# Causal attention with layer norm and a routed mixture of experts

A Trainium2 kernel in raw Bass for eight cores, and a series of changes to it. Each change is traced through the code, then its result is given.

Each core owns eight row tiles; TensorE forms scores and values per head, VectorE takes maxima and adds the outputs into `stream`, and the normalised rows go to `xt` and `d_x1`. Routing gives every expert a token list, from which Pool gathers rows with `fetch_rows`; TensorE transposes them, and VectorE and ScalarE copy the result into `xt`. Per expert, eleven `m1` steps with `silu` and `mul` fill the `hcol` blocks, and `m2` runs four column groups of eight tiles, which VectorE (even n) and ScalarE (odd n) copy into `yslot`. The sync engine stores these to `d_y`, and during the next expert Pool gathers them back with `fetch_y` and VectorE adds them with `combine`; the last expert is added by `add_half`. Counting semaphores such as `s_m2ev`, `s_y`, `s_cb` and `s_comb` order the engines and the reuse of buffers.

## The inputs

The reference program's inputs, by name, type and shape, before any split over the cores:

~~~text
L0_attn_x: float32 [4, 2048, 2048]
L0_ffn_gate_w: float32 [16, 2048]
L0_ffn_w13: float32 [16, 2816, 2048]
L0_ffn_w2: float32 [16, 2048, 1408]
L0_ffn_sw13: float32 [5632, 2048]
L0_ffn_sw2: float32 [2048, 2816]
~~~

## The kernel

This version passes the check below. Parts that the changes do not touch are left out, as marked.

~~~python
import numpy as np
import ml_dtypes
import concourse.bass as bass
import concourse.mybir as mybir
from concourse import bacc
from concourse.bass_utils import run_bass_kernel_spmd
F32 = mybir.dt.float32
BF16 = mybir.dt.bfloat16
I32 = mybir.dt.int32
I16 = mybir.dt.int16
U32 = mybir.dt.uint32
U8 = mybir.dt.uint8
AF = mybir.ActivationFunctionType
ALU = mybir.AluOpType
AX = mybir.AxisListType
B = 4
L = 2048
H = 2048
NH = 16
NT = 8
NE = 16
IC = 11
SCALE = 1.0 / float(np.sqrt(128.0))
CBIG = 1.0e30
CAP = 1024
TORD = [0, 4, 1, 5, 2, 6, 3, 7]
N_LIST = [16, 14, 12, 10, 8, 6, 4, 2]
SEQ = [0, 7, 1, 6, 2, 5, 3, 4]
STEPS = 8 * NH
LAG = 6
VW = 130
PRE = [(e, 6) for e in range(14)]
PRE_AT = [0, 1, 3, 4, 6, 7, 9, 11, 12, 14, 15, 17, 18, 20]
JORD = [x for i in range(11) for x in (i, 11 + i)]
SJORD = [x for i in range(22) for x in (i, 22 + i)]
def build_program(nc):
    d_xmy = nc.dram_tensor("xmy", [1024, H], F32, kind="ExternalInput").ap()
    d_xv = nc.dram_tensor("xv", [NH, 128, L], F32, kind="ExternalInput").ap()
    d_xk = nc.dram_tensor("xk", [NH, 128, L], F32, kind="ExternalInput").ap()
    d_w13 = nc.dram_tensor("w13t", [NE, 11, 128, 4096], F32, kind="ExternalInput").ap()
    d_sw13 = nc.dram_tensor("sw13t", [22, 128, 4096], F32, kind="ExternalInput").ap()
    d_w2 = nc.dram_tensor("w2t", [NE, 4, 128, IC * 512], F32, kind="ExternalInput").ap()
    d_sw2 = nc.dram_tensor("sw2t", [8, 128, IC * 512], F32, kind="ExternalInput").ap()
    d_gw = nc.dram_tensor("gwt", [16, 128, 16], F32, kind="ExternalInput").ap()
    d_id = nc.dram_tensor("identb", [128, 128], BF16, kind="ExternalInput").ap()
    d_mask = nc.dram_tensor("maskb", [128, 256], BF16, kind="ExternalInput").ap()
    d_one = nc.dram_tensor("onesb", [128, 128], BF16, kind="ExternalInput").ap()
    d_lts = nc.dram_tensor("ltsm", [128, 128], BF16, kind="ExternalInput").ap()
    d_gcon = nc.dram_tensor("gcon", [128, 48], F32, kind="ExternalInput").ap()
    d_tokid = nc.dram_tensor("tokid", [128, 8], I32, kind="ExternalInput").ap()
    d_out = nc.dram_tensor("out", [1024, H], F32, kind="ExternalOutput").ap()
    d_x1 = nc.dram_tensor("x1rows", [1024, H], BF16, kind="Internal").ap()
    d_list = nc.dram_tensor("toklist", [128 * 128, 1], I32, kind="Internal").ap()
    d_ybase = nc.dram_tensor("ybase", [128, NE * 32], F32, kind="ExternalInput").ap()
    d_y = nc.dram_tensor("yrows", [CAP, H], BF16, kind="Internal").ap()
    d_pre = nc.dram_tensor("w13bf", [len(PRE), 128, 4096], BF16, kind="Internal").ap()
    d_yaddr = nc.dram_tensor("yaddr", [1, NE * 32], I32, kind="Internal").ap()
    y_bytes = d_y.bitcast(U8).rearrange("r c -> (r c)")
    from contextlib import ExitStack
    with ExitStack() as ctx:
        def sb(name, cols, dt):
            return ctx.enter_context(nc.sbuf_tensor(name, [128, cols], dt))
        def sem(name):
            return ctx.enter_context(nc.semaphore(name))
        stream = sb("stream", NT * H, F32)
# ... lines 66 to 78 left out
        nreg = sb("nreg", NE * 10, I16)
        gcon = sb("gconb", 48, F32)
        tokid = sb("tokidb", 8, I32)
        stv = sb("stat", 96, F32)
        ps_big = ctx.enter_context(nc.psum_tensor("pb_big", [128, 2048], F32))
        ps_small = ctx.enter_context(nc.psum_tensor("pb_small", [128, 1024], F32))
        pbth = [ctx.enter_context(nc.psum_tensor(f"pbt{i}", [128, 1024], BF16)) for i in "AB"]
# ... lines 86 to 88 left out
        s_xin = [sem(f"s_xin{i}") for i in range(NT)]
        s_const = sem("s_const")
        s_constc = sem("s_constc")
        s_gw = sem("s_gw")
        s_kin = [sem(f"s_kin{i}") for i in range(2)]
        s_vin = [sem(f"s_vin{i}") for i in range(2)]
        s_kcast = sem("s_kcast")
        s_vcast = sem("s_vcast")
        s_w13 = [sem(f"s_w13{i}") for i in "abcd"]
        s_pre = [sem(f"s_pre{i}") for i in range(7)]
        s_w2 = [sem(f"s_w2{i}") for i in "ab"]
        s_out = sem("s_out")
        s_qk = sem("s_qk")
        s_max = sem("s_max")
        s_exp = sem("s_exp")
        s_pt = [sem(f"s_pt{i}") for i in range(10)]
        s_pv = sem("s_pv")
        s_pvev = sem("s_pvev")
        s_xt = sem("s_xt")
# ... lines 108 to 114 left out
        s_gmx = sem("s_gmx")
        s_gexp = sem("s_gexp")
        s_msk = sem("s_msk")
        s_pos = sem("s_pos")
        s_idx = sem("s_idx")
        s_fill = sem("s_fill")
        s_filled = sem("s_filled")
        s_ids = sem("s_ids")
        s_list = sem("s_list")
        s_xr = [sem(f"s_xr{i}") for i in range(4)]
        s_tr = [sem("s_tr0"), sem("s_tr1")]
        s_trev = [sem("s_trev0"), sem("s_trev1")]
        s_m1g = sem("s_m1g")
        s_m1u = sem("s_m1u")
        s_silu = sem("s_silu")
        s_mul = sem("s_mul")
        s_m2 = sem("s_m2")
        s_m2ev = [sem("s_m2ev0"), sem("s_m2ev1")]
        s_y = [sem(f"s_y{i}") for i in range(8)]
        s_cb = [sem(f"s_cb{i}") for i in range(3)]
        s_cbz = sem("s_cbz")
        s_tail = [sem(f"s_tail{i}") for i in range(8)]
        s_half = [sem(f"s_half{i}") for i in range(2)]
        s_nb = sem("s_nb")
        s_lnb = sem("s_lnb")
        s_addr = sem("s_addr")
        s_yz = sem("s_yz")
        s_zero = sem("s_zero")
        s_addrd = sem("s_addrd")
        s_comb = sem("s_comb")
        def ar(off, n):
            return arena[:, off:off + n]
        VB = [xt[:, 2080 * i:2080 * i + 16 * VW] for i in range(3)]
        KTB = [ar(15360 + 2048 * i, 2048) for i in range(2)]
        KIN = [wbufs[i][:].bitcast(F32) for i in range(2)]
        VIN = [wbufs[2 + i][:].bitcast(F32) for i in range(2)]
        IDT, ONE = idb[:], oneb[:]
        def units(i):
            ncols = N_LIST[SEQ[i % 8]] * 128
            return [(0, 1024), (1024, ncols)] if i % 2 == 0 else [(0, ncols)]
        def unit_no(i, u):
            return 3 * (i // 2) + (u if i % 2 == 0 else 2)
        def s_psum(i):
            return ps_big if i % 2 == 0 else ps_small
        def p_buf(i):
            r = i // 2 % 3
            return xt[:, 6240 + 2048 * r:8288 + 2048 * r] if i % 2 == 0 else xt[:, 12384 + 1024 * r:13408 + 1024 * r]
        def pt_buf(i):
            r = i // 2 % 5
            return ar(2048 * r, 2048) if i % 2 == 0 else ar(10240 + 1024 * r, 1024)
        def pt_use(i):
            return 16 * (i // 10 + 1)
        def o_psum(i):
            return pbth[i % 2][:].bitcast(F32)
        def junk(n):
            return ar(16384, H) if n == 0 else sgs[0][:].bitcast(BF16)
        XR0, CB0, H0 = 0, 8192, 14336
        GWS = ar(H0 + 11008, 256)
        def scratch(off, cols):
            return ar(H0 + 4096 + 2 * off, 2 * cols).bitcast(F32)
        def st_tile(tt):
            return stream[:, tt * H:(tt + 1) * H]
        def x1r(tt):
            return ar(tt * H, H) if tt < 7 else wsbufs[1][:, 0:H]
        def xrow(t):
            return ar(XR0 + (t % 4) * H, H)
        def yslot(i):
            return ar(CB0 + i * 512, 512)
        def cbuf(t):
            return ar(CB0 + (t % 3) * H, H)
        def hcol(k, half):
            return ar(H0 + k * 1024 + half * 512, 512)
        def m1_no(e, k):
            return 22 + e * 11 + k
        def m2_bank(n):
            return pbs[n % 6][:, 0:512]
        def turn_after(g, i):
            return 3 * g + i if i < 3 and 3 * g + i < 8 else None
        def m2_no(e, g, i):
            return 64 + e * 32 + g * 8 + i
        def xr_use(e, t):
            return 2 * e + t // 4 + 1
        def cb_use(e, t):
            return (8 * e + t) // 3 + 1
        cidx2 = maskb[:, 0:32].bitcast(I32)
        def tail_slot(half, t):
            return ar(XR0 + t * 1024, 1024) if half == 0 else ar(H0 + t * 1024, 1024)
        def cslot(e, t):
            return (8 * e + t) % 3
        with nc.Block() as block:
            @block.sync
            def _(E):
                def load_k(h):
                    if h >= 2:
                        E.wait_ge(s_kcast, h - 1)
                    E.dma_start(out=KIN[h % 2], in_=d_xk[h]).then_inc(s_kin[h % 2], 16)
                def load_v(h):
                    if h >= 2:
                        E.wait_ge(s_vcast, h - 1)
                    E.dma_start(out=VIN[h % 2], in_=d_xv[h]).then_inc(s_vin[h % 2], 16)
# ... lines 215 to 218 left out
                for i in range(STEPS):
                    h, idx = divmod(i, 8)
                    ncols = N_LIST[SEQ[idx]] * 128
                    if idx == 2 and h + 2 < NH:
                        load_k(h + 2)
                        load_v(h + 2)
# ... lines 225 to 236 left out
                    E.wait_ge(s_cast, idx + 1)
                    E.dma_start_transpose(
                        out=xt[:].rearrange("p (hc t) -> p hc t", hc=16)[:, :, tt * 128:(tt + 1) * 128],
                        in_=x1r(tt)).then_inc(s_xt, 16)
                for tt in SEQ:
                    E.dma_start(out=d_x1[tt * 128:(tt + 1) * 128, :], in_=x1r(tt)).then_inc(s_x1, 16)
                E.wait_ge(s_addr, 1)
                E.dma_start(out=d_yaddr, in_=scratch(1280, 512)[0:1, :].bitcast(I32)).then_inc(s_addrd, 16)
                E.wait_ge(s_zero, 1)
                for a in range(CAP // 128):
                    E.dma_start(out=d_y[a * 128:(a + 1) * 128, :], in_=xrow(3)).then_inc(s_yz, 16)
                E.wait_ge(s_ids, 16 * 48)
                E.dma_start(out=tlist[:], in_=d_list.rearrange("(p c) o -> p (c o)", p=128)
                            ).then_inc(s_list, 16)
                E.wait_ge(s_addrd, 16)
                for e in range(NE):
                    if e > 0:
                        E.wait_ge(s_comb, 8 * e)
                    for g in range(4):
                        n0 = e * 32 + g * 8
                        regs = [E.alloc_register(f"yaddr{n0 + i}") for i in range(8)]
                        E.load(regs, d_yaddr[0:1, n0:n0 + 8])
                        at = [E.snap(r, donate=True) for r in regs]
                        for i in range(8):
                            n = m2_no(e, g, i)
                            rows = y_bytes[bass.ds(at[i], 128 * 2 * H)].rearrange("(p c) -> p c", p=128)
                            E.wait_ge(s_m2ev[n % 2], n // 2 + 1)
# ... lines 264 to 276 left out
            def _(E):
                def cast_k(h):
                    E.wait_ge(s_kin[h % 2], 16 * (h // 2 + 1))
                    if h >= 2:
                        E.wait_ge(s_qk, 12 * (h - 1))
                    E.tensor_copy(KTB[h % 2], KIN[h % 2]).then_inc(s_kcast, 1)
                def cast_v(h):
                    E.wait_ge(s_vin[h % 2], 16 * (h // 2 + 1))
                    if h >= 3:
                        E.wait_ge(s_pv, 8 * (h - 2))
                    E.tensor_copy(VB[h % 3].rearrange("p (kt d) -> p kt d", d=VW)[:, :, 0:128],
                                  VIN[h % 2].rearrange("p (kt d) -> p kt d", d=128)).then_inc(s_vcast, 1)
                def load_w13(j):
                    if j >= 22 + NE * 11:
                        return
                    if j >= 4:
                        E.wait_ge(s_m1u, j - 3)
                    src = d_sw13[j] if j < 22 else d_w13[(j - 22) // 11, (j - 22) % 11]
                    if j >= 22 and divmod(j - 22, 11) in PRE:
                        n = PRE.index(divmod(j - 22, 11))
                        E.wait_ge(s_pre[n % 7], 16 * (n // 7 + 1))
                        src = d_pre[n]
                    E.dma_start(out=wbufs[j % 4][:], in_=src).then_inc(s_w13[j % 4], 16)
                def pre_cast(j):
                    if j in PRE_AT:
                        n = PRE_AT.index(j)
                        E.dma_start(out=d_pre[n], in_=d_w13[PRE[n][0], PRE[n][1]]).then_inc(s_pre[n % 7], 16)
                def load_w2(wj):
                    if wj >= 8 + NE * 4:
                        return
                    if wj >= 2:
                        E.wait_ge(s_m2, 8 * (wj - 1))
                    src = d_sw2[wj] if wj < 8 else d_w2[(wj - 8) // 4, (wj - 8) % 4]
                    E.dma_start(out=wsbufs[wj % 2][:], in_=src).then_inc(s_w2[wj % 2], 16)
                def fetch_rows(e, t):
                    if e >= NE:
                        return
                    if t >= 4:
                        E.wait_ge(s_tr[1], 8 * e + t - 3)
                    elif e > 0:
                        E.wait_ge(s_tr[1], 8 * e + t - 3)
                    E.indirect_dma_start(
                        out=xrow(t), out_offset=None, in_=d_x1,
                        in_offset=bass.IndirectOffsetOnAxis(
                            ap=tlist[:, e * 8 + t:e * 8 + t + 1].bitcast(U32), axis=0),
                        bounds_check=last_row, oob_is_err=False).then_inc(s_xr[t % 4], 16)
                def fetch_y(e, t):
                    if e < 0:
# ... lines 325 to 328 left out
                    if 8 * e + t >= 3:
                        E.wait_ge(s_comb, 8 * e + t - 2)
                    E.indirect_dma_start(
                        out=ar(CB0 + cslot(e, t) * H, H), out_offset=None, in_=d_y,
                        in_offset=bass.IndirectOffsetOnAxis(
                            ap=cidx[:, t * 16 + e:t * 16 + e + 1].bitcast(U32), axis=0),
                        bounds_check=last_y, oob_is_err=False).then_inc(s_cb[cslot(e, t)], 16)
                last_row, last_y, last_id = (E.alloc_register(n) for n in ("last_row", "last_y", "last_id"))
                E.reg_mov(last_row, 1023)
                E.reg_mov(last_y, CAP - 1)
                E.reg_mov(last_id, 128 * 128 - 1)
                for h in range(NH):
                    cast_k(h)
                    cast_v(h)
                    if h == 1:
                        E.dma_start(out=GWS.rearrange("p (a b) -> p a b", b=16),
                                    in_=d_gw.rearrange("a p b -> p a b")).then_inc(s_gw, 16)
                E.wait_ge(s_kcast, NH)
                E.wait_ge(s_vcast, NH)
                E.wait_ge(s_pv, STEPS)
                for j in range(2):
                    load_w13(j)
                E.wait_ge(s_xt, 16 * NT)
                for j in range(2, 4):
                    load_w13(j)
                load_w2(0)
                for j in range(11):
                    load_w13(j + 4)
                    pre_cast(j)
                    if j == 5:
                        E.wait_ge(s_x1, 16 * NT)
                        load_w2(1)
                    if j == 2:
                        E.wait_ge(s_idx, 1)
                        E.wait_ge(s_filled, 16)
                    if j >= 3:
                        for n in range(6 * (j - 3), 6 * (j - 2)):
                            tt, r = divmod(n, 6)
                            E.indirect_dma_start(
                                out=d_list, out_offset=bass.IndirectOffsetOnAxis(
                                    ap=ridx[:, n:n + 1].bitcast(U32), axis=0),
                                in_=tokid[:, tt:tt + 1], in_offset=None,
                                bounds_check=last_id, oob_is_err=False).then_inc(s_ids, 16)
                for wj in range(4):
                    load_w2(wj + 2)
                for j in range(11, 22):
                    load_w13(j + 4)
                    pre_cast(j)
                    if j == 13:
                        E.wait_ge(s_list, 16)
                        E.wait_ge(s_x1, 16 * NT)
                        E.wait_ge(s_yz, 16 * (CAP // 128))
                        for t in range(4):
                            fetch_rows(0, t)
                for wj in range(4, 8):
                    if wj < 6:
                        for t in ((4, 5, 6), (7,))[wj - 4]:
                            fetch_rows(0, t)
                    load_w2(wj + 2)
                E.wait_ge(s_cbz, 1)
                for e in range(NE):
                    for k in range(11):
# ... lines 391 to 395 left out
                            fetch_y(e - 1, k - 1)
                        if k in (2, 3, 9, 10):
                            fetch_rows(e + 1, {2: 0, 3: 1, 9: 2, 10: 3}[k])
                    for g in range(4):
                        if g < 2:
                            for t in ((4, 5, 6), (7,))[g]:
                                fetch_rows(e + 1, t)
                        load_w2(8 + e * 4 + g + 2)
                last_y2 = E.alloc_register("last_y2")
                E.reg_mov(last_y2, 2 * CAP - 1)
                E.wait_ge(s_tr[1], 8 * NE)
                for half in range(2):
                    if half == 1:
                        E.wait_ge(s_half[0], 8)
                    for i in range(8):
                        E.wait_ge(s_y[i], 16 * (4 * (NE - 1) + 2 + 2 * half))
                    for t in SEQ:
                        E.indirect_dma_start(
                            out=tail_slot(half, t), out_offset=None, in_=d_y.rearrange("r (h c) -> (r h) c", h=2),
                            in_offset=bass.IndirectOffsetOnAxis(
                                ap=cidx2[:, half * 8 + t:half * 8 + t + 1].bitcast(U32), axis=0),
                            bounds_check=last_y2, oob_is_err=False).then_inc(s_tail[t], 16)
            @block.tensor
            def _(E):
                def scores(i):
                    h, idx = divmod(i, 8)
                    ncols = N_LIST[SEQ[idx]] * 128
                    for u, (lo, hi) in enumerate(units(i)):
# ... lines 424 to 427 left out
                        for c in range(lo, hi, 512):
                            w = min(512, hi - c)
                            ins = E.matmul(s_psum(i)[:, c:c + w], KTB[h % 2][:, ncols - 128:ncols],
                                           KTB[h % 2][:, c:c + w], start=True, stop=not (last and c + w == hi))
                        if last:
                            ins = E.matmul(s_psum(i)[:, ncols - 256:ncols], IDT, maskb[:], start=False, stop=True)
                        ins.then_inc(s_qk, 1)
                def values(i):
                    h, idx = divmod(i, 8)
                    N = N_LIST[SEQ[idx]]
                    E.wait_ge(s_pt[i % 10], pt_use(i))
                    if i >= 2:
                        E.wait_ge(s_pvev, i - 1)
                    for kt in range(N):
                        ins = E.matmul(o_psum(i)[:, 0:129], pt_buf(i)[:, kt * 128:(kt + 1) * 128],
                                       VB[h % 3][:, kt * VW:kt * VW + 129],
                                       start=(kt == 0), stop=(kt == N - 1))
                    ins.then_inc(s_pv, 1)
# ... lines 446 to 461 left out
                for hc in range(16):
                    for tt in range(NT):
                        ins = E.matmul(pb4[:, tt * 16:(tt + 1) * 16],
                                       xt[:, hc * 1024 + tt * 128: hc * 1024 + (tt + 1) * 128],
                                       GWS[:, hc * 16:(hc + 1) * 16],
                                       start=(hc == 0 and tt == 0), stop=(hc == 15 and tt == NT - 1),
                                       skip_group_check=True)
                ins.then_inc(s_gmm, 1)
                def positions():
                    mask = ar(H0 + 10752, 128)
                    E.wait_ge(s_msk, 1)
                    E.matmul(pb5[:, 0:128], ltsb[:], mask, start=True, stop=False, skip_group_check=True)
                    for t in range(NT):
                        for t2 in range(t + 1, NT):
                            E.matmul(pb5[:, t2 * 16:(t2 + 1) * 16], ONE, mask[:, t * 16:(t + 1) * 16],
                                     start=False, stop=False, skip_group_check=True)
                    for t in range(NT):
                        ins = E.matmul(pb5[:, 128:144], ONE, mask[:, t * 16:(t + 1) * 16],
                                       start=False, stop=(t == NT - 1), skip_group_check=True)
                    ins.then_inc(s_pos, 1)
                def m1(j, widths):
                    wbuf = wbufs[j % 4]
                    E.wait_ge(s_w13[j % 4], 16 * (j // 4 + 1))
                    for part, (free, done) in enumerate(((s_silu, s_m1g), (s_mul, s_m1u))):
                        if j > 0:
                            E.wait_ge(free, j)
                        for hc in range(16):
                            for half in range(2):
                                dst = pbs[2 * part + half][:, 0:512]
                                rhs = xt[:, hc * 1024 + half * 512: hc * 1024 + (half + 1) * 512]
                                if widths is not None:
                                    dst = dst.shape_from_register(widths[half])
                                    rhs = rhs.shape_from_register(widths[half])
# ... lines 495 to 497 left out
                def m2(n, wj, t, width):
                    if n >= 6:
                        E.wait_ge(s_m2ev[n % 2], n // 2 - 2)
                    dst = m2_bank(n)
                    if width is not None:
                        dst = dst.shape_from_register(width)
                    for ici in range(IC):
                        rhs = wsbufs[wj % 2][:, ici * 512:(ici + 1) * 512]
                        if width is not None:
                            rhs = rhs.shape_from_register(width)
                        ins = E.matmul(dst, ar(H0 + ici * 1024 + t * 128, 128), rhs,
                                       start=(ici == 0), stop=(ici == IC - 1), skip_group_check=True)
                    ins.then_inc(s_m2, 1)
                def turn_rows(e, t):
                    if e >= NE:
                        return
                    E.wait_ge(s_xr[t % 4], 16 * xr_use(e, t))
                    for b in range(2):
                        if 8 * e + t > 0:
                            E.wait_ge(s_trev[b], 8 * e + t)
                        for q in range(8):
                            hc = 8 * b + q
                            ins = E.transpose(pbth[b][:, q * 128:(q + 1) * 128],
                                              xrow(t)[:, hc * 128:(hc + 1) * 128], IDT)
                        ins.then_inc(s_tr[b], 1)
                def shared_m2(ihalf):
                    E.wait_ge(s_mul, 11 * (ihalf + 1))
                    if ihalf == 0:
                        E.wait_ge(s_idx, 1)
                    for wj in range(4 * ihalf, 4 * ihalf + 4):
                        E.wait_ge(s_w2[wj % 2], 16 * (wj // 2 + 1))
                        for tt in range(NT):
                            m2(wj * 8 + tt, wj, tt, None)
                            if wj >= 4 and turn_after(wj - 4, tt) is not None:
                                turn_rows(0, turn_after(wj - 4, tt))
                    for b in range(2):
                        E.wait_ge(s_m2ev[b], 16 * (ihalf + 1))
                m1(0, None)
                positions()
                for j in range(1, 11):
                    m1(j, None)
                shared_m2(0)
                for j in range(11, 22):
# ... lines 541 to 567 left out
            def _(E):
# ... lines 569 to 572 left out
                def peak(i):
                    for u, (lo, hi) in enumerate(units(i)):
                        E.wait_ge(s_qk, unit_no(i, u) + 1)
                        c = i % 8 + 16 * u
                        E.reduce_max(stv[:, c:c + 1], s_psum(i)[:, lo:hi], axis=AX.X, negate=True)
                def shift(i):
                    dst, first = stv[:, 8 + i % 8:9 + i % 8], stv[:, i % 8:i % 8 + 1]
                    if i % 2 == 0:
                        ins = E.tensor_scalar(dst, first, stv[:, 16 + i % 8:17 + i % 8], SCALE,
                                              op0=ALU.min, op1=ALU.mult)
                    else:
                        ins = E.tensor_scalar(dst, first, SCALE, None, op0=ALU.mult)
                    ins.then_inc(s_max, 1)
                def total(j):
                    E.wait_ge(s_pv, j + 1)
                    E.reciprocal(stv[:, 24 + j % 8:25 + j % 8], o_psum(j)[:, 128:129])
                def add_out(j):
                    h, idx = divmod(j, 8)
                    s = SEQ[idx]
                    if h == 0:
                        E.wait_ge(s_xin[s], 16)
                    dst = stream[:, s * H + h * 128: s * H + (h + 1) * 128]
                    E.scalar_tensor_tensor(out=dst, in0=o_psum(j)[:, 0:128], scalar=stv[:, 24 + j % 8:25 + j % 8],
                                           in1=dst, op0=ALU.mult, op1=ALU.add).then_inc(s_pvev, 1)
                def ln_sum(idx):
                    E.reduce_sum(stv[:, 32 + idx:33 + idx], st_tile(SEQ[idx]), axis=AX.X)
# ... lines 599 to 653 left out
                def te(ap):
                    return ap.rearrange("p (t e) -> p t e", e=16)
                def over_e(ap):
                    return ap.unsqueeze(2).to_broadcast([128, 8, 16])
                def over_t(ap):
                    return ap.unsqueeze(1).to_broadcast([128, 8, 16])
# ... lines 660 to 702 left out
                def place():
                    E.wait_ge(s_pos, 1)
                    E.drain()
                    E.tensor_scalar(ridx[:, 0:16], pb5[:, 128:144], 255.0, None, op0=ALU.add)
                    E.tensor_copy(pos, pb5[:, 0:128])
                    E.drain()
# ... lines 709 to 721 left out
                    E.tensor_copy(cpi, cp)
                    E.tensor_tensor(te(cp), te(cp), over_t(gcon[:, 16:32]), op=ALU.add)
                    E.tensor_scalar(ge, mk, -32768.0, 32768.0, op0=ALU.mult, op1=ALU.add)
                    E.drain()
# ... lines 726 to 732 left out
                    E.drain()
                    E.tensor_scalar(cpi, cpi, 7, None, op0=ALU.logical_shift_right)
                    E.drain()
                    E.tensor_tensor(cp, pos.bitcast(I32), cpi, op=ALU.add)
                    E.drain()
                    E.tensor_tensor(te(cp), te(cp), over_t(gcon[:, 32:48]), op=ALU.add)
                    E.drain()
                    E.tensor_tensor(
# ... lines 741 to 748 left out
                    for half, cnt in ((0, na), (1, nb)):
                        E.tensor_scalar(nview[:, half, :], cnt, 1.0, None, op0=ALU.max)
                    for i, t in enumerate(TORD):
                        E.tensor_scalar(ge[:, i * 16:(i + 1) * 16], (na, nb)[t // 4], 128.0 * (t % 4), 511.0,
                                        op0=ALU.is_gt, op1=ALU.mult)
                    E.drain()
                    E.tensor_scalar(nview[:, 2:10, :], ge.rearrange("p (i e) -> p i e", e=16), 1.0, None, op0=ALU.add)
                    E.drain().then_inc(s_idx, 1)
                    E.tensor_scalar(ge, ge, 0.0, float(1 << 28), op0=ALU.is_equal, op1=ALU.mult)
# ... lines 758 to 763 left out
                def mul(j):
                    k = j if j < 11 else (j - 11) % 11
                    E.wait_ge(s_m1u, j + 1)
                    E.wait_ge(s_silu, j + 1)
                    for half in range(2):
                        ins = E.tensor_mul(hcol(k, half), sgs[half][:], pbs[2 + half][:, 0:512])
                    ins.then_inc(s_mul, 1)
                def shared_ev(wj):
                    q, hb = divmod(wj, 2)
                    for tt in range(NT):
                        n = wj * 8 + tt
                        c0 = tt * H + (q % 2) * 1024 + hb * 512
                        dst = stream[:, c0:c0 + 512]
                        E.wait_ge(s_m2, n + 1)
                        E.scalar_tensor_tensor(out=dst, in0=m2_bank(n), scalar=1.0, in1=dst,
                                               op0=ALU.mult, op1=ALU.add).then_inc(s_m2ev[n % 2], 1)
                        if wj >= 4 and turn_after(wj - 4, tt) is not None:
                            turned(0, turn_after(wj - 4, tt))
                def turned(e, t):
                    if e >= NE:
                        return
                    E.wait_ge(s_tr[0], 8 * e + t + 1)
                    E.tensor_copy(xt[:].rearrange("p (hc c) -> p hc c", hc=16)[:, 0:8, t * 128:(t + 1) * 128],
                                  pbth[0][:].rearrange("p (a b) -> p a b", a=8)).then_inc(s_trev[0], 1)
                def combine(e, t):
                    if e < 0:
                        return
                    E.wait_ge(s_cb[cslot(e, t)], 16 * cb_use(e, t))
                    E.scalar_tensor_tensor(out=st_tile(t), in0=ar(CB0 + cslot(e, t) * H, H),
                                           scalar=comb[:, t * 16 + e:t * 16 + e + 1], in1=st_tile(t),
                                           op0=ALU.mult, op1=ALU.add).then_inc(s_comb, 1)
                def add_half(half, idx):
                    t = SEQ[idx]
                    dst = st_tile(t)[:, half * 1024:half * 1024 + 1024]
                    E.wait_ge(s_tail[t], 16 * (half + 1))
                    E.scalar_tensor_tensor(out=dst, in0=tail_slot(half, t),
                                           scalar=comb[:, t * 16 + NE - 1:t * 16 + NE], in1=dst, op0=ALU.mult,
                                           op1=ALU.add, accum_out=stv[:, 32 * half + idx:32 * half + idx + 1]
                                           ).then_inc(s_half[half], 1)
                E.wait_ge(s_ln, NT)
                choose()
# ... lines 805 to 814 left out
                E.wait_ge(s_x1, 16 * NT)
                E.memset(ar(CB0, 3 * H), 0.0).then_inc(s_cbz, 1)
                for j in range(11, 22):
                    mul(j)
                for wj in range(4, 8):
                    shared_ev(wj)
                E.drain()
                for e in range(NE):
                    for k in range(11):
                        mul(m1_no(e, k))
                        if 3 <= k:
                            combine(e - 1, k - 3)
                    if e > 0:
                        E.wait_ge(s_comb, 8 * e)
                    for g in range(4):
                        for i in range(8):
                            n = m2_no(e, g, i)
                            if n % 2 == 0:
                                E.wait_ge(s_m2, n + 1)
                                if e * 4 + g > 0:
                                    E.wait_ge(s_y[i], 16 * (e * 4 + g))
                                E.tensor_copy(yslot(i), m2_bank(n)).then_inc(s_m2ev[0], 1)
                            if turn_after(g, i) is not None:
                                turned(e + 1, turn_after(g, i))
                            if e == NE - 1 and g == 3:
                                add_half(0, i)
                def normal(idx):
                    tt = SEQ[idx]
                    E.tensor_scalar(st_tile(tt), st_tile(tt), stv[:, 48 + idx:49 + idx], stv[:, 72 + idx:73 + idx],
                                    op0=ALU.subtract, op1=ALU.mult).then_inc(s_ln, 1)
# ... lines 845 to 855 left out
            def _(E):
                for dst, src in ((IDT, d_id), (maskb[:], d_mask)):
                    E.dma_start(out=dst, in_=src).then_inc(s_const, 16)
                for dst, src in ((ONE, d_one), (ltsb[:], d_lts), (gcon[:], d_gcon), (tokid[:], d_tokid),
                                 (scratch(2440, 512), d_ybase)):
                    E.dma_start(out=dst, in_=src).then_inc(s_constc, 16)
                for i in range(STEPS):
                    E.wait_ge(s_max, i + 1)
# ... lines 864 to 868 left out
                def ln_squares(g):
                    for idx in range(4 * g, 4 * g + 4):
                        tt = SEQ[idx]
                        E.wait_ge(s_pvev, 8 * (NH - 1) + idx + 1)
                        if idx > 0:
                            E.wait_ge(s_sq, idx)
                        E.activation(junk(0), st_tile(tt), AF.Square, accum_out=stv[:, 40 + idx:41 + idx]
                                     ).then_inc(s_sq, 1)
                def half_squares(half, idx):
                    E.wait_ge(s_half[half], idx + 1)
                    E.wait_ge(s_sq, NT * (1 + half) + idx)
                    c = 8 + 32 * half + idx
                    E.activation(junk(1), st_tile(SEQ[idx])[:, half * 1024:half * 1024 + 1024], AF.Square,
                                 accum_out=stv[:, c:c + 1]).then_inc(s_sq, 1)
                def ln_std(n, g):
                    E.wait_ge(s_var, 2 * n + g + 1)
                    E.activation(stv[:, 88 + 4 * g:92 + 4 * g], stv[:, 56 + 4 * g:60 + 4 * g], AF.Sqrt
                                 ).then_inc(s_std, 1)
# ... lines 887 to 896 left out
                def silu(j):
                    E.wait_ge(s_m1g, j + 1)
                    if j > 0:
                        E.wait_ge(s_mul, j)
                    for half in range(2):
                        ins = E.activation(sgs[half][:], pbs[half][:, 0:512], AF.Silu)
                    ins.then_inc(s_silu, 1)
                def turned(e, t):
                    if e >= NE:
                        return
                    E.wait_ge(s_tr[1], 8 * e + t + 1)
                    E.activation(xt[:].rearrange("p (hc c) -> p hc c", hc=16)[:, 8:16, t * 128:(t + 1) * 128],
                                 pbth[1][:].rearrange("p (a b) -> p a b", a=8), AF.Copy).then_inc(s_trev[1], 1)
                for j in range(22):
                    silu(j)
                for t in range(8):
                    turned(0, t)
                for e in range(NE):
                    for k in range(11):
                        silu(m1_no(e, k))
                    E.wait_ge(s_cbz, 1)
                    if e > 0:
                        E.wait_ge(s_comb, 8 * e)
                    for g in range(4):
                        for i in range(8):
                            n = m2_no(e, g, i)
                            if n % 2 == 1:
                                E.wait_ge(s_m2, n + 1)
                                if e * 4 + g > 0:
                                    E.wait_ge(s_y[i], 16 * (e * 4 + g))
                                E.activation(yslot(i), m2_bank(n), AF.Copy).then_inc(s_m2ev[1], 1)
                            if turn_after(g, i) is not None:
                                turned(e + 1, turn_after(g, i))
                for idx in range(8):
# ... lines 931 to 941 left out
def _host_prep(L0_ffn_gate_w, L0_ffn_w13, L0_ffn_w2, L0_ffn_sw13, L0_ffn_sw2):
    gw = np.asarray(L0_ffn_gate_w, dtype=np.float32)
    w13 = np.asarray(L0_ffn_w13, dtype=np.float32)
    w2 = np.asarray(L0_ffn_w2, dtype=np.float32)
    sw13 = np.asarray(L0_ffn_sw13, dtype=np.float32)
    sw2 = np.asarray(L0_ffn_sw2, dtype=np.float32)
    w13t = w13.reshape(16, 22, 128, 16, 128).transpose(0, 1, 4, 3, 2).reshape(16, 22, 128, 2048)
    w13t = np.ascontiguousarray(
        w13t[:, JORD].reshape(16, 11, 2, 128, 2048).transpose(0, 1, 3, 2, 4).reshape(16, 11, 128, 4096))
    sw13t = sw13.reshape(44, 128, 16, 128).transpose(0, 3, 2, 1).reshape(44, 128, 2048)
    sw13t = np.ascontiguousarray(
        sw13t[SJORD].reshape(22, 2, 128, 2048).transpose(0, 2, 1, 3).reshape(22, 128, 4096))
    w2t = np.ascontiguousarray(
        w2.transpose(0, 2, 1).reshape(16, 11, 128, 4, 512).transpose(0, 3, 2, 1, 4).reshape(16, 4, 128, 5632))
    sw2t = np.ascontiguousarray(
        sw2.T.reshape(2, 11, 128, 4, 512).transpose(0, 3, 2, 1, 4).reshape(8, 128, 5632))
    gwt = np.ascontiguousarray(gw.T.reshape(16, 128, 16))
    identb = np.eye(128, dtype=ml_dtypes.bfloat16)
    dd = np.arange(128)[:, None]
    kl = np.arange(128)[None, :]
    onesb = np.ones((128, 128), dtype=ml_dtypes.bfloat16)
    masks = np.zeros((2, 128, 256), dtype=np.float32)
    masks[1, :, 0:128] = -CBIG
    masks[:, :, 128:256] = -CBIG * (kl > dd)
    masks = masks.astype(ml_dtypes.bfloat16)
    lts = (dd < kl).astype(ml_dtypes.bfloat16)
    ee = np.arange(16, dtype=np.float32)
    gcon = np.broadcast_to(np.concatenate([ee, 0 * ee, ee * 8])[None, :], (128, 48)).copy()
    tokid = np.ascontiguousarray(np.arange(1024, dtype=np.int32).reshape(8, 128).T)
    e, g, i = np.meshgrid(np.arange(16), np.arange(4), np.arange(8), indexing="ij")
    yb = (0 * e + np.array(TORD)[i] * 128) * (2 * H) + g * 1024
    ybase = np.broadcast_to(yb.reshape(1, -1).astype(np.float32), (128, 512)).copy()
    return (w13t, sw13t, w2t, sw2t, gwt, identb, onesb, masks,
            lts, gcon, tokid, ybase)
def _row_tiles(role):
    return [(N_LIST[s] - 1 - role) for s in range(8)]
def kernel(L0_attn_x, L0_ffn_gate_w, L0_ffn_w13, L0_ffn_w2, L0_ffn_sw13, L0_ffn_sw2):
    x = np.asarray(L0_attn_x, dtype=np.float32)
    (w13t, sw13t, w2t, sw2t, gwt, identb, onesb, masks,
     lts, gcon, tokid, ybase) = _host_prep(
        L0_ffn_gate_w, L0_ffn_w13, L0_ffn_w2, L0_ffn_sw13, L0_ffn_sw2)
    nc = bacc.Bacc("TRN2", target_bir_lowering=False)
    build_program(nc)
    in_maps = []
    for c in range(8):
        b, role = c // 2, c % 2
        tiles = _row_tiles(role)
        rows = np.concatenate([np.arange(t * 128, (t + 1) * 128) for t in tiles])
        xk = x[b].reshape(16, 128, NH, 128)[[t ^ role for t in range(16)]]
        in_maps.append({
            "xmy": np.ascontiguousarray(x[b][rows]),
            "xv": np.ascontiguousarray(xk.transpose(2, 1, 0, 3).reshape(NH, 128, L)),
            "xk": np.ascontiguousarray(xk.transpose(2, 3, 0, 1).reshape(NH, 128, L)),
            "w13t": w13t,
            "sw13t": sw13t,
# ... lines 997 to 999 left out
            "identb": identb,
            "maskb": np.ascontiguousarray(masks[role]),
            "onesb": onesb,
            "ltsm": lts,
            "gcon": gcon,
            "tokid": tokid,
            "ybase": ybase,
        })
    res = run_bass_kernel_spmd(nc, in_maps, core_ids=list(range(8)))
    out = np.empty((B, L, H), dtype=np.float32)
    for c in range(8):
        b, role = c // 2, c % 2
# ... lines 1012 to 1016 left out
~~~

## The check

Each version is built for the chip and then run in the instruction-level simulator with its race detector on. The run must end, and the outputs must be finite and agree with the reference within bounds. A version can fail by a data race (a PSUM bank conflict among them), a semaphore race, a deadlock, NaN or inf, wrong values, a read of memory that it has not written, or a refusal by the build. The simulator fills memory that was never written with NaN and refuses most reads of bytes that still belong to an earlier tile.

## Change 1, to the kernel above

~~~diff
--- before.py
+++ after.py
@@ -29,8 +29,6 @@
 STEPS = 8 * NH
 LAG = 6
 VW = 130
-PRE = [(e, 6) for e in range(14)]
-PRE_AT = [0, 1, 3, 4, 6, 7, 9, 11, 12, 14, 15, 17, 18, 20]
 JORD = [x for i in range(11) for x in (i, 11 + i)]
 SJORD = [x for i in range(22) for x in (i, 22 + i)]
 def build_program(nc):
@@ -52,8 +50,7 @@
     d_x1 = nc.dram_tensor("x1rows", [1024, H], BF16, kind="Internal").ap()
     d_list = nc.dram_tensor("toklist", [128 * 128, 1], I32, kind="Internal").ap()
     d_ybase = nc.dram_tensor("ybase", [128, NE * 32], F32, kind="ExternalInput").ap()
-    d_y = nc.dram_tensor("yrows", [CAP, H], BF16, kind="Internal").ap()
-    d_pre = nc.dram_tensor("w13bf", [len(PRE), 128, 4096], BF16, kind="Internal").ap()
+    d_y = nc.dram_tensor("yrows", [2 * CAP, H], BF16, kind="Internal").ap()
     d_yaddr = nc.dram_tensor("yaddr", [1, NE * 32], I32, kind="Internal").ap()
     y_bytes = d_y.bitcast(U8).rearrange("r c -> (r c)")
     from contextlib import ExitStack
@@ -95,7 +92,6 @@
         s_kcast = sem("s_kcast")
         s_vcast = sem("s_vcast")
         s_w13 = [sem(f"s_w13{i}") for i in "abcd"]
-        s_pre = [sem(f"s_pre{i}") for i in range(7)]
         s_w2 = [sem(f"s_w2{i}") for i in "ab"]
         s_out = sem("s_out")
         s_qk = sem("s_qk")
@@ -243,15 +239,15 @@
                 E.wait_ge(s_addr, 1)
                 E.dma_start(out=d_yaddr, in_=scratch(1280, 512)[0:1, :].bitcast(I32)).then_inc(s_addrd, 16)
                 E.wait_ge(s_zero, 1)
-                for a in range(CAP // 128):
+                for a in range(2 * CAP // 128):
                     E.dma_start(out=d_y[a * 128:(a + 1) * 128, :], in_=xrow(3)).then_inc(s_yz, 16)
                 E.wait_ge(s_ids, 16 * 48)
                 E.dma_start(out=tlist[:], in_=d_list.rearrange("(p c) o -> p (c o)", p=128)
                             ).then_inc(s_list, 16)
                 E.wait_ge(s_addrd, 16)
                 for e in range(NE):
-                    if e > 0:
-                        E.wait_ge(s_comb, 8 * e)
+                    if e > 1:
+                        E.wait_ge(s_comb, 8 * (e - 1))
                     for g in range(4):
                         n0 = e * 32 + g * 8
                         regs = [E.alloc_register(f"yaddr{n0 + i}") for i in range(8)]
@@ -292,15 +288,7 @@
                     if j >= 4:
                         E.wait_ge(s_m1u, j - 3)
                     src = d_sw13[j] if j < 22 else d_w13[(j - 22) // 11, (j - 22) % 11]
-                    if j >= 22 and divmod(j - 22, 11) in PRE:
-                        n = PRE.index(divmod(j - 22, 11))
-                        E.wait_ge(s_pre[n % 7], 16 * (n // 7 + 1))
-                        src = d_pre[n]
                     E.dma_start(out=wbufs[j % 4][:], in_=src).then_inc(s_w13[j % 4], 16)
-                def pre_cast(j):
-                    if j in PRE_AT:
-                        n = PRE_AT.index(j)
-                        E.dma_start(out=d_pre[n], in_=d_w13[PRE[n][0], PRE[n][1]]).then_inc(s_pre[n % 7], 16)
                 def load_w2(wj):
                     if wj >= 8 + NE * 4:
                         return
@@ -335,7 +323,7 @@
                         bounds_check=last_y, oob_is_err=False).then_inc(s_cb[cslot(e, t)], 16)
                 last_row, last_y, last_id = (E.alloc_register(n) for n in ("last_row", "last_y", "last_id"))
                 E.reg_mov(last_row, 1023)
-                E.reg_mov(last_y, CAP - 1)
+                E.reg_mov(last_y, 2 * CAP - 1)
                 E.reg_mov(last_id, 128 * 128 - 1)
                 for h in range(NH):
                     cast_k(h)
@@ -354,7 +342,6 @@
                 load_w2(0)
                 for j in range(11):
                     load_w13(j + 4)
-                    pre_cast(j)
                     if j == 5:
                         E.wait_ge(s_x1, 16 * NT)
                         load_w2(1)
@@ -373,11 +360,10 @@
                     load_w2(wj + 2)
                 for j in range(11, 22):
                     load_w13(j + 4)
-                    pre_cast(j)
                     if j == 13:
                         E.wait_ge(s_list, 16)
                         E.wait_ge(s_x1, 16 * NT)
-                        E.wait_ge(s_yz, 16 * (CAP // 128))
+                        E.wait_ge(s_yz, 16 * (2 * CAP // 128))
                         for t in range(4):
                             fetch_rows(0, t)
                 for wj in range(4, 8):
~~~

The change loads every `w13` slice straight from `d_w13`, doubles `d_y`, its zeroing and `last_y`, and lets the stores of expert `e` wait for `8 * (e - 1)` combines. Two things are to be checked: whether every `fetch_y` read of expert `e - 1` precedes expert `e`'s stores to the same `d_y` rows, and whether the awaited `s_yz` count covers all zeroing stores.

`gcon` and `ybase` still give every expert the same `d_y` rows, so expert e's stores must follow all eight gathers of expert e - 1. The sync engine issues each store behind `E.wait_ge(s_m2ev[n % 2], n // 2 + 1)`. That count includes evacuation n itself, on VectorE for even n and ScalarE for odd n, and both engines still pass `E.wait_ge(s_comb, 8 * e)` before expert e's first `yslot` write. `s_comb` at 8 * e means eight combines for each of experts 0 to e - 1, and every `combine` first waits for the full 16 of its gather on `s_cb`. The reads are over, so the weaker sync wait decides nothing.

The zeroing loop runs `2 * CAP // 128` = 16 times and adds 16 each, 256 on `s_yz`. Pool waits for exactly 256 before `fetch_rows(0, t)` overwrites `xrow(3)`, the source of the zeros. `last_y` = 2047 names the last of the 2048 rows. Weight loads read the input `d_w13`, still behind `s_m1u`.

Verdict: it passes the check.

Result: the version passed the check.

## Change 2, to the kernel above

~~~diff
--- before.py
+++ after.py
@@ -822,10 +822,8 @@
                 for e in range(NE):
                     for k in range(11):
                         mul(m1_no(e, k))
-                        if 3 <= k:
-                            combine(e - 1, k - 3)
-                    if e > 0:
-                        E.wait_ge(s_comb, 8 * e)
+                        if 2 <= k <= 9:
+                            combine(e - 1, k - 2)
                     for g in range(4):
                         for i in range(8):
                             n = m2_no(e, g, i)
@@ -914,9 +912,6 @@
                 for e in range(NE):
                     for k in range(11):
                         silu(m1_no(e, k))
-                    E.wait_ge(s_cbz, 1)
-                    if e > 0:
-                        E.wait_ge(s_comb, 8 * e)
                     for g in range(4):
                         for i in range(8):
                             n = m2_no(e, g, i)
~~~

The change runs each `combine` one `k` step earlier and drops the `s_comb` and `s_cbz` waits before the `yslot` writes on two engines. Two things are to be checked: whether every `combine` of expert `e - 1` has read its `cbuf` before either engine writes an overlapping `yslot`, and whether each `fetch_y` can be issued without waiting on work behind the earlier `combine`.

VectorE runs `combine(e - 1, k - 2)` at k = 2 to 9, so all eight stand in front of `mul(m1_no(e, 10))`, and its own `yslot` writes stand behind it. ScalarE writes an odd `yslot` only after `E.wait_ge(s_m2, n + 1)`. `m2` reads h blocks `ici` = 0 to 10, and block 10 is what that `mul` writes. The kernel is free of races and the tensor stream is unchanged, so this read follows the `mul`; VectorE's queue is a strict FIFO, as the Trainium skill's PSUM page states, so the combines are over. For `s_cbz`, the memset precedes `mul(11)` on VectorE, and `silu(12)` waits for `s_mul` at 12.

`fetch_y(e - 1, t)` waits for `s_comb` at 8 * (e - 1) + t - 2, which `combine(e - 1, t - 3)` supplies. From t = 3 on Pool calls it at k = t + 1 (t = 0 to 2 all at k = 1); `combine(e - 1, t)` now stands at k = t + 2. With loads four ahead and waiting for `s_m1u` at `j - 3`, Pool's step needs at least one `m1` less than the `mul` before that combine. No circle closes.

Verdict: it passes the check.

Result: the version passed the check.

## Change 3, to the kernel above

~~~diff
--- before.py
+++ after.py
@@ -335,7 +335,7 @@
                         bounds_check=last_y, oob_is_err=False).then_inc(s_cb[cslot(e, t)], 16)
                 last_row, last_y, last_id = (E.alloc_register(n) for n in ("last_row", "last_y", "last_id"))
                 E.reg_mov(last_row, 1023)
-                E.reg_mov(last_y, CAP - 1)
+                E.reg_mov(last_y, 2 * CAP - 1)
                 E.reg_mov(last_id, 128 * 128 - 1)
                 for h in range(NH):
                     cast_k(h)
@@ -354,7 +354,6 @@
                 load_w2(0)
                 for j in range(11):
                     load_w13(j + 4)
-                    pre_cast(j)
                     if j == 5:
                         E.wait_ge(s_x1, 16 * NT)
                         load_w2(1)
~~~

The change raises `last_y` to `2 * CAP - 1` and removes the `pre_cast` call from the first loop of eleven steps. Two things are to be checked: whether every `cidx` row that `fetch_y` accepts under `last_y` lies inside `d_y`, and whether each `d_pre[n]` that `load_w13` reads is written and its `s_pre[n % 7]` reaches the awaited count.

`d_y` has `CAP` = 1024 rows, so a bound of 2047 would also admit rows 1024 to 2047, outside it. `ybase` places tiles at rows 0 to 896 with no offset per expert, so stored rows end at 1023. In any case `fetch_y` returns for a negative expert, and its first gather needs expert 0's finished output; expert 0's own weights are read before that.

`PRE_AT` lists seven steps below 11 and seven from 11 on. Without the call in the first loop, `d_pre[0]` to `d_pre[6]` have no writer. The second loop casts n = 7 to 13, each adding 16 to `s_pre[n % 7]`. `load_w13(28)` is `PRE[0]`, that is (0, 6): it waits for `s_pre[0]` at 16, and the cast of n = 7 at step 11 supplies that after writing `d_pre[7]`.

The load passes its wait and reads `d_pre[0]`, never written and so full of NaN, as the source for `wbufs[0]`. A second fault, n = 7 waiting for 32 on a semaphore that only reaches 16, comes 77 loads later, with expert 7.

Verdict: it produces NaN or inf.

Result: the version produced NaN or inf.

~~~text
NonfiniteError: w13bf has 524288 nan elements, 100%
~~~

## Change 4, on top of change 1

~~~diff
--- before.py
+++ after.py
@@ -388,11 +388,9 @@
                                 fetch_rows(e + 1, t)
                         load_w2(8 + e * 4 + g + 2)
                 last_y2 = E.alloc_register("last_y2")
-                E.reg_mov(last_y2, 2 * CAP - 1)
+                E.reg_mov(last_y2, 4 * CAP - 1)
                 E.wait_ge(s_tr[1], 8 * NE)
                 for half in range(2):
-                    if half == 1:
-                        E.wait_ge(s_half[0], 8)
                     for i in range(8):
                         E.wait_ge(s_y[i], 16 * (4 * (NE - 1) + 2 + 2 * half))
                     for t in SEQ:
@@ -952,10 +950,10 @@
     masks = masks.astype(ml_dtypes.bfloat16)
     lts = (dd < kl).astype(ml_dtypes.bfloat16)
     ee = np.arange(16, dtype=np.float32)
-    gcon = np.broadcast_to(np.concatenate([ee, 0 * ee, ee * 8])[None, :], (128, 48)).copy()
+    gcon = np.broadcast_to(np.concatenate([ee, ee % 2 * CAP, ee * 8])[None, :], (128, 48)).copy()
     tokid = np.ascontiguousarray(np.arange(1024, dtype=np.int32).reshape(8, 128).T)
     e, g, i = np.meshgrid(np.arange(16), np.arange(4), np.arange(8), indexing="ij")
-    yb = (0 * e + np.array(TORD)[i] * 128) * (2 * H) + g * 1024
+    yb = (e % 2 * CAP + np.array(TORD)[i] * 128) * (2 * H) + g * 1024
     ybase = np.broadcast_to(yb.reshape(1, -1).astype(np.float32), (128, 512)).copy()
     return (w13t, sw13t, w2t, sw2t, gwt, identb, onesb, masks,
             lts, gcon, tokid, ybase)
~~~

The change places odd experts' rows in the second half of `d_y`, doubles `last_y2` to match, and drops the `s_half[0]` wait between the two tail gathers. Two things are to be checked: whether `gcon` and `ybase` keep expert `e`'s stores off rows `fetch_y` still reads, and whether `s_tail[t]` at 16 in `add_half` can only mean that the half-0 gather has landed.

`gcon[:, 16:32]` and `ybase` both carry `e % 2 * CAP`, so gathered rows and stored bytes agree. The highest tile starts at row 1024 + 896 = 1920 and ends at 2047, the last row of `d_y` in the version it starts from. Expert e stores into the half that e - 1 does not use; that half was last read for e - 2, and the sync wait for `8 * (e - 1)` combines covers it. This place holds.

`add_half(0, idx)` waits for `s_tail[t]` at 16 with t = `SEQ[idx]`, and both tail gathers of t add 16 there. Pool issues half 1 once every `s_y[i]` is 16 * 64. The last store of slot 6 follows VectorE's evacuation at i = 6, which stands behind `add_half(0, 5)`, so idx 0 to 5 are ordered. `add_half(0, 6)` and `add_half(0, 7)` stand after that evacuation, and no wait of Pool covers them.

The half-1 gather of `SEQ[6]` can therefore add while the wait for 16 is open. The Trainium skill's DMA page says that engines post their increments separately, so 16 may mix both gathers, with half-0 rows still missing.

Verdict: it fails with a semaphore race.

Result: the version failed with a semaphore race.

~~~text
SemaphoreRace: Pool (I-2992) increments semaphore 186:s_tail3 from 16 to 32 and is not ordered after DVE (I-31491)'s wait for it >= 16, which can be met by Pool (I-2976) (incremented it to 16) and also by this update: on hardware the wait may pass after either.
~~~

## Change 5, to the kernel above

~~~diff
--- before.py
+++ after.py
@@ -402,7 +402,7 @@
                                 fetch_rows(e + 1, t)
                         load_w2(8 + e * 4 + g + 2)
                 last_y2 = E.alloc_register("last_y2")
-                E.reg_mov(last_y2, 2 * CAP - 1)
+                E.reg_mov(last_y2, 4 * CAP - 1)
                 E.wait_ge(s_tr[1], 8 * NE)
                 for half in range(2):
                     if half == 1:
@@ -966,10 +966,10 @@
     masks = masks.astype(ml_dtypes.bfloat16)
     lts = (dd < kl).astype(ml_dtypes.bfloat16)
     ee = np.arange(16, dtype=np.float32)
-    gcon = np.broadcast_to(np.concatenate([ee, 0 * ee, ee * 8])[None, :], (128, 48)).copy()
+    gcon = np.broadcast_to(np.concatenate([ee, ee % 2 * CAP, ee * 8])[None, :], (128, 48)).copy()
     tokid = np.ascontiguousarray(np.arange(1024, dtype=np.int32).reshape(8, 128).T)
     e, g, i = np.meshgrid(np.arange(16), np.arange(4), np.arange(8), indexing="ij")
-    yb = (0 * e + np.array(TORD)[i] * 128) * (2 * H) + g * 1024
+    yb = (e % 2 * CAP + np.array(TORD)[i] * 128) * (2 * H) + g * 1024
     ybase = np.broadcast_to(yb.reshape(1, -1).astype(np.float32), (128, 512)).copy()
     return (w13t, sw13t, w2t, sw2t, gwt, identb, onesb, masks,
             lts, gcon, tokid, ybase)
~~~

The change adds an offset of `CAP` rows for odd experts to `gcon` and `ybase`, and raises `last_y2` to `4 * CAP - 1`. Two things are to be checked: whether every store address built from `ybase` lies inside `d_y` as allocated, and whether `fetch_y`, bounded by `last_y`, still gathers every selected row that `cidx` names for odd experts.

`d_y` has 1024 rows of 4096 bytes, 4194304 in all. For odd e, `yb` now starts at 1024 * 4096 = 4194304, so every store address of an odd expert lies past the end. The kernel already marks tiles without rows by `float(1 << 28)`, so a store that misses `d_y` stops nothing.

In `fetch_y`, `gcon[:, 16:32]` lifts odd experts' rows to 1024 and above while `last_y` stays 1023. `oob_is_err=False` drops them silently, and `combine` scales what the slot held before. Those sums are wrong, but only the final comparison of the outputs would show it.

The tail gather comes sooner. It views `d_y` as `"r (h c) -> (r h) c"`, 2048 half rows numbered 0 to 2047. Expert `NE - 1` = 15 is odd, so its row r becomes 1024 + r, and its half rows 2 * (1024 + r) + half start at 2048. `last_y2` = 4 * 1024 - 1 = 4095 lets all of them through. The gather for half 0 then reads outside `d_y`.

Verdict: it reads memory that it has not written, or goes out of bounds.

Result: the version read memory that it had not written, or went out of bounds.

~~~text
IndexError: indirect indices [2048, 2050, 2052, 2054, 2056, 2058, 2060, 2062, 2064, 2066, 2068, 2070, 2072, 2074, 2076, 2078, 2080, 2082, 2084, 2086, 2088, 2090, 2092, 2094, 2096, 2098, 2100, 2102, 2104, 2106, 2108, 2110, 2112, 2114, 2116, 2118, 2120, 2122, 2124, 2126, 2128, 2130, 2132, 2134, 2136, 2138, 2140, 2142, 2144, 2146, 2148, 2150, 2152, 2154, 2156, 2158, 2160, 2162] address outside the 2097152-element indirect tensor and the bounds check lets them through
~~~
